# Attention tail rework: the softmax division is folded into the layer norm's epsilon, P·V comes out already transposed, and the Pool loops are unrolled

A Trainium2 kernel in raw Bass, reviewed for correctness before it was run.

## The reference

~~~python
import numpy as np
import jax
import jax.numpy as jnp
def _softmax(x, axis=-1):
    return jax.nn.softmax(x, axis=axis)
def _gelu(x):
    return jax.nn.gelu(x, approximate=True)
def _silu(x):
    return jax.nn.silu(x)
def _sigmoid(x):
    return jax.nn.sigmoid(x)
def _layernorm(x, axis=-1, eps=1e-05):
    m = jnp.mean(x, axis=axis, keepdims=True)
    v = jnp.var(x, axis=axis, keepdims=True)
    return (x - m) / jnp.sqrt(v + eps)
def _scatter_add(tgt, idx, src, axis=0):
    return tgt.at[idx].add(src)
def _segment_sum(src, seg, n):
    return jax.ops.segment_sum(src, seg, n)
kernel_name = 'mk_sandwich_d1_jaxref_r4_2899e7'
def setup_inputs(seed: int=0):
    np.random.seed(seed)
    _w = jnp.asarray
    def _L0_attn_setup():
        import jax, jax.numpy as jnp
        import numpy as np
        B, S, DIM, HD = (64, 200, 256, 128)
        BASE = 10000.0
        def _rope(t, cos, sin):
            tr = t[..., 0::2]
            ti = t[..., 1::2]
            rr = tr * cos - ti * sin
            ri = tr * sin + ti * cos
            return jnp.stack([rr, ri], axis=-1).reshape(t.shape)
        key = jax.random.key(seed)
        ks = jax.random.split(key, 5)
        x = jax.random.normal(ks[0], (B, S, DIM), jnp.float32)
        si = DIM ** (-0.5)
        so = HD ** (-0.5)
        wq = jax.random.normal(ks[1], (HD, DIM), jnp.float32) * si
        wk = jax.random.normal(ks[2], (HD, DIM), jnp.float32) * si
        wv = jax.random.normal(ks[3], (HD, DIM), jnp.float32) * si
        wo = jax.random.normal(ks[4], (DIM, HD), jnp.float32) * so
        return {'x': x, 'wq': wq, 'wk': wk, 'wv': wv, 'wo': wo}
    _L0_attn_in = _L0_attn_setup()
    def _L0_ffn_setup():
        import jax, jax.numpy as jnp
        import numpy as np
        EPS = 1e-09
        RMS_EPS = 1e-06
        TOP_K = 2
        LOOPS = 2
        def _rmsnorm(x, w):
            var = jnp.mean(x * x, axis=-1, keepdims=True)
            return x * jax.lax.rsqrt(var + RMS_EPS) * w
        def _swiglu(x, w1, w3, w2):
            h = jax.nn.silu(x @ w1) * (x @ w3)
            return h @ w2
        key = jax.random.key(seed)
        ks = jax.random.split(key, 5)
        B, S, D, F, E = (4, 512, 256, 512, 8)
        z = jax.random.normal(ks[0], (B, S, D), dtype=jnp.float32)
        norm_w = jnp.ones((D,), dtype=jnp.float32)
        router_w = jax.random.normal(ks[1], (D, E), dtype=jnp.float32) * 0.02
        w1 = jax.random.normal(ks[2], (E, D, F), dtype=jnp.float32) * 0.02
        w3 = jax.random.normal(ks[3], (E, D, F), dtype=jnp.float32) * 0.02
        w2 = jax.random.normal(ks[4], (E, F, D), dtype=jnp.float32) * 0.02
        return {'z': z, 'norm_w': norm_w, 'router_w': router_w, 'w1': w1, 'w3': w3, 'w2': w2}
    _L0_ffn_in = _L0_ffn_setup()
    _d = {'L0_attn_x': _L0_attn_in['x'], 'L0_attn_wq': _L0_attn_in['wq'], 'L0_attn_wk': _L0_attn_in['wk'], 'L0_attn_wv': _L0_attn_in['wv'], 'L0_attn_wo': _L0_attn_in['wo'], 'L0_ffn_norm_w': _L0_ffn_in['norm_w'], 'L0_ffn_router_w': _L0_ffn_in['router_w'], 'L0_ffn_w1': _L0_ffn_in['w1'], 'L0_ffn_w3': _L0_ffn_in['w3'], 'L0_ffn_w2': _L0_ffn_in['w2']}
    _x0 = _d['L0_attn_x']
    _d['L0_attn_x'] = jax.random.normal(jax.random.fold_in(jax.random.key(seed), 1), (2, 2048, 256), dtype=_x0.dtype)
    del _x0
    return _d
def reference(L0_attn_x, L0_attn_wq, L0_attn_wk, L0_attn_wv, L0_attn_wo, L0_ffn_norm_w, L0_ffn_router_w, L0_ffn_w1, L0_ffn_w3, L0_ffn_w2):
    def _L0_attn_ref(x, wq, wk, wv, wo):
        import jax, jax.numpy as jnp
        import numpy as np
        B, S, DIM, HD = (64, 200, 256, 128)
        BASE = 10000.0
        def _rope(t, cos, sin):
            tr = t[..., 0::2]
            ti = t[..., 1::2]
            rr = tr * cos - ti * sin
            ri = tr * sin + ti * cos
            return jnp.stack([rr, ri], axis=-1).reshape(t.shape)
        hd = wq.shape[0]
        seq = x.shape[1]
        q = jnp.einsum('bsd,hd->bsh', x, wq)
        k = jnp.einsum('bsd,hd->bsh', x, wk)
        v = jnp.einsum('bsd,hd->bsh', x, wv)
        inv_freq = 1.0 / BASE ** (jnp.arange(0, hd, 2, dtype=jnp.float32) / hd)
        t = jnp.arange(seq - 1, dtype=jnp.float32)
        ang = t[:, None] * inv_freq[None, :]
        cos, sin = (jnp.cos(ang), jnp.sin(ang))
        apply_rope = lambda z: jnp.concatenate([z[:, :1], _rope(z[:, 1:], cos, sin)], axis=1)
        q = apply_rope(q)
        k = apply_rope(k)
        scale = float(np.sqrt(hd))
        w = jax.nn.softmax(jnp.einsum('bqh,bkh->bqk', q, k) / scale, axis=-1)
        out = jnp.einsum('bqk,bkh->bqh', w, v)
        return jnp.einsum('bsh,dh->bsd', out, wo)
    def _L0_ffn_ref(z, norm_w, router_w, w1, w3, w2):
        import jax, jax.numpy as jnp
        import numpy as np
        EPS = 1e-09
        RMS_EPS = 1e-06
        TOP_K = 2
        LOOPS = 2
        def _rmsnorm(x, w):
            var = jnp.mean(x * x, axis=-1, keepdims=True)
            return x * jax.lax.rsqrt(var + RMS_EPS) * w
        def _swiglu(x, w1, w3, w2):
            h = jax.nn.silu(x @ w1) * (x @ w3)
            return h @ w2
        B, S, D = z.shape
        E = router_w.shape[-1]
        T = B * S
        for _ in range(LOOPS):
            z_norm = _rmsnorm(z, norm_w)
            logits = z_norm @ router_w
            scores = jax.nn.softmax(logits, axis=-1)
            topk_vals, topk_idx = jax.lax.top_k(scores, TOP_K)
            topk_vals = topk_vals / (jnp.sum(topk_vals, axis=-1, keepdims=True) + EPS)
            cw = jnp.sum(jax.nn.one_hot(topk_idx, E, dtype=z.dtype) * topk_vals[..., None], axis=-2)
            flat_z = z_norm.reshape(T, D)
            flat_cw = cw.reshape(T, E)
            mixed = jnp.zeros((T, D), dtype=z.dtype)
            for e in range(E):
                mixed = mixed + flat_cw[:, e:e + 1] * _swiglu(flat_z, w1[e], w3[e], w2[e])
            z = z + mixed.reshape(B, S, D)
        return z
    x = L0_attn_x
    x = x + _layernorm(_L0_attn_ref(_layernorm(x, axis=-1), L0_attn_wq, L0_attn_wk, L0_attn_wv, L0_attn_wo), axis=-1)
    x = x + _layernorm(_L0_ffn_ref(_layernorm(x, axis=-1), L0_ffn_norm_w, L0_ffn_router_w, L0_ffn_w1, L0_ffn_w3, L0_ffn_w2), axis=-1)
    return x
_drawn_inputs = setup_inputs
def setup_inputs(seed=0):
    import zlib
    import numpy as np
    out = dict(_drawn_inputs(seed))
    spreads = {'L0_ffn_norm_w': (1.0, 0.6)}
    factors = {'L0_ffn_router_w': 4.253, 'L0_ffn_w1': 3.705, 'L0_ffn_w3': 3.655, 'L0_ffn_w2': 3.656}
    for name, (base, spread) in spreads.items():
        noise = np.random.default_rng([zlib.crc32(name.encode()), seed]).standard_normal(out[name].shape)
        drawn = base * np.exp(spread * noise) if base else spread * noise
        out[name] = jnp.asarray(drawn.astype(out[name].dtype))
    for name, factor in factors.items():
        out[name] = (out[name] * factor).astype(out[name].dtype)
    return out
~~~

## The kernel before

This version passed the check below.

Parts that the change does not touch are left out, as marked.

~~~python
from contextlib import ExitStack
import concourse.bass as bass
import numpy as np
from concourse import mybir
ALU = mybir.AluOpType
ACT = mybir.ActivationFunctionType
AX = mybir.AxisListType
F32 = mybir.dt.float32
F16 = mybir.dt.float16
I32 = mybir.dt.int32
U32 = mybir.dt.uint32
ABSMAX = bass.bass_isa.ReduceOp.absmax
P = 128
B, S, D, HD = 2, 2048, 256, 128
NE, FF, LOOPS = 8, 512, 2
DC, FC = D // P, FF // P
NT = S // P
PAIRS = NT // 2
KB = S // 512
TILES = 2 * S // P + NE - 1
ROWS = TILES * P
ZW = D + 2
UNROLL = 3
AHEAD = 4
GROUP = 512
NG = (2 * DC * FF + FC * D) // GROUP
SPLITS = 2
EW = NG * 2 * GROUP
LN_EPS, RMS_EPS, GATE_EPS = 1e-5, 1e-6, 1e-9
W_EXP = 9
X_SCALE = 2.0**11
QKV_SCALE = 2.0**-15
P_SCALE = 2.0**14
ARENA = 17776
EXP_BITS = 0x7F800000
ROPE_BASE = 10000.0
def rope_table():
    inv = np.float32(1.0) / np.float32(ROPE_BASE) ** (np.arange(0, HD, 2, dtype=np.float32) / np.float32(HD))
    ang = np.arange(S - 1, dtype=np.float32)[:, None] * inv[None, :]
    cos = np.concatenate([np.ones((1, HD // 2), np.float32), np.cos(ang)])
    sin = np.concatenate([np.zeros((1, HD // 2), np.float32), np.sin(ang)])
    return (np.stack([cos, sin, cos], axis=1) * np.float32(QKV_SCALE)).astype(np.float32)
def sandwich_kernel(nc, x, wq, wk, wv, wo, norm_w, router_w, w1, w3, w2, rope, out, sorted_rows, expert_rows, token_rows):
    with ExitStack() as ctx:
        def sb(name, shape, dt=F32):
            return ctx.enter_context(nc.sbuf_tensor(name, shape, dt))
        def sem(name):
            return ctx.enter_context(nc.semaphore(name))
# ... lines 49 to 131 left out
        probs = take(S)
        pT = take(2 * S // 2).bitcast(F16).rearrange("p (l s) -> p l s", l=2)
        qkT = take(2 * 2 * S // 2).bitcast(F16).rearrange("p (l m s) -> p l m s", l=2, m=2)
        v_sb = take(NT * 2 * HD // 2).bitcast(F16)
        v_tiles = v_sb.rearrange("p (t l h) -> p t l h", t=NT, l=2)
        tab = take(NT * 3 * HD // 2)
        first_hot_p = tab[:, 0 : NT * P].bitcast(F16)
        first_hot_t = tab[:, NT * P : NT * P + NT * TILES].bitcast(F16)
        shared = take(2 * 2 * 2 * HD)
        rot = shared.rearrange("p (u m n) -> p u m n", u=2, m=2)
        o_tok, o_part = shared[:, 0:HD], shared[:, HD : 2 * HD]
        oT = shared[:, 2 * HD : 2 * HD + P].bitcast(F16).rearrange("p (l t) -> p l t", l=2)
        y_norm = shared[:, 2 * HD + P : 2 * HD + P + D]
        qk_tok = take(2 * 2 * HD).rearrange("p (u n) -> p u n", u=2)
        xn = take(2 * D).rearrange("p (u d) -> p u d", u=2)
        first_row, first_split = xn[:, 0, :], xn[:, 1, :].bitcast(F16)
        xT = take(2 * 2 * D // 2).bitcast(F16).rearrange("p (l u c t) -> p l u c t", l=2, u=2, c=DC)
        w_tmp = take(GROUP)
        attn_raw = probs[:, 0 : 4 * D].rearrange("p (m n) -> p m n", m=4)
        wqkvT = take(DC * 2 * 3 * HD // 2).bitcast(F16).rearrange("p (c l n) -> p c l n", c=DC, l=2)
        woT = take(2 * D // 2).bitcast(F16).rearrange("p (l n) -> p l n", l=2)
        stats = take(NT * 6).rearrange("p (t k) -> p t k", t=NT)
        mean_x = take(NT)
        rstd_x = take(NT)
        shift_x = take(NT)
        tmp_x = take(4 * NT).rearrange("p (k t) -> p k t", k=4)
        row_max = take(2)
        neg_max = take(1)
        row_sum = take(2)
        row_rec = take(1)
        y_stats = take(6)
        y_mv = take(2)
        y_var = take(1)
        y_negmean = take(1)
        y_rstd = take(1)
        y_shift = take(1)
        psum_s = ctx.enter_context(nc.psum_tensor("psum_s", [P, S], F32))
        psum_t = [ctx.enter_context(nc.psum_tensor(f"psum_t{i}", [P, 512], F32)) for i in range(2)]
        psum_o = ctx.enter_context(nc.psum_tensor("psum_o", [P, 512], F32))
        psum_y = ctx.enter_context(nc.psum_tensor("psum_y", [P, 512], F32))
        C = NT * NE
        psum_z = (psum_o[:, :], psum_t[0][:, :])
        psum_l = (psum_y[:, 0:C], psum_t[1][:, 0:C])
        psum_r = (psum_y[:, C : 3 * C], psum_y[:, 0 : 2 * C])
        token_sums = (psum_s[:, 0:512], psum_t[0][:, :])
        s_x = [sem(f"x_loaded{i}") for i in range(4)]
# ... lines 178 to 213 left out
        s_negmax = sem("neg_max_ready")
        s_exp = sem("probs_ready")
        s_tp = sem("probs_turned")
        s_p_hi = sem("pT_hi")
        s_p_lo = sem("pT_lo")
        s_pv = sem("weighted_values_ready")
        s_sum = sem("row_sum_ready")
        s_rec = sem("row_rec_ready")
        s_o_part = sem("o_part_ready")
        s_o = sem("o_ready")
        s_to = sem("o_turned")
        s_o_hi = sem("oT_hi")
        s_o_lo = sem("oT_lo")
        s_proj = sem("projection_ready")
        s_ystat = sem("y_stats_ready")
        s_ymv = sem("y_mean_var_ready")
        s_held = sem("waits_held")
        s_held_p = sem("pool_waits_held")
        s_yvar = sem("y_var_ready")
        s_yrstd = sem("y_rstd_ready")
        s_yshift = sem("y_shift_ready")
        s_ynorm = sem("y_norm_ready")
        s_x1 = sem("x1_ready")
        s_fstat = sem("z_statistics")
        s_fvar = sem("z_variance_ready")
# ... lines 239 to 263 left out
        QUADS = NT // slots
        MARKED = 8
        PARTS = 2 * NT // MARKED
# ... lines 267 to 270 left out
        def layer_norm_root(pool, n, h, tiles):
            pool.wait_ge(s_fvar, n)
            nc.gpsimd.tensor_tensor(f_rstd[:, h, tiles], f_var[:, h, tiles], neg_half[:, tiles], ALU.pow).then_inc(s_frstd, 1)
        def rms_root(pool, r):
            pool.wait_ge(s_ms, r + 1)
            nc.gpsimd.tensor_tensor(rms[:, r % B, :], mean_sq[:, r % B, :], neg_half[:, :], ALU.pow).then_inc(s_rms, 1)
# ... lines 277 to 300 left out
        END = len(order) - 1
# ... lines 302 to 307 left out
        def shifted_logits(dve, link, r):
# ... lines 309 to 321 left out
            link(nc.vector.tensor_reduce(tiny[:, 0, :], logit, AX.X, ALU.max))
            nc.vector.tensor_tensor(logit, logit, per_tile(tiny[:, 0, :]), ALU.subtract).then_inc(s_shift, 1)
        def softmax(dve, link, r):
            score = tok_exp(r_score)
# ... lines 326 to 385 left out
        def mark_tiles(hot_t):
            shape = [P, 2 * NT, TILES]
            nc.vector.tensor_tensor(hot_t.rearrange("p (n t) -> p n t", t=TILES), place_tile[:, :].unsqueeze(2).to_broadcast(shape),
                              tile_no[:, :].unsqueeze(1).to_broadcast(shape), ALU.is_equal).then_inc(s_hot_t, 1)
        def mark_lanes(hot_p, first, count):
            for n in range(count):
# ... lines 392 to 438 left out
        def counts(pe, r):
# ... lines 440 to 442 left out
            nc.tensor.matmul(psum_r[r > 0][:, 0:C], before[:, :], r_count, start=True, stop=True)
            nc.tensor.matmul(psum_r[r > 0][:, C : 2 * C], ones[:, :], r_count, start=True, stop=True).then_inc(s_count, 1)
        def copy_zT(act, r, p, half):
            act.wait_ge(s_tz, r * PAIRS + p + 1)
            nc.scalar.activation(zT[:, half, :, :, :].rearrange("p u c t -> p (u c t)"), psum_z[r > 0],
                                 ACT.Copy).then_inc(s_znT, 1)
        def exps(act, r):
            act.wait_ge(s_shift, r + 1)
# ... lines 451 to 485 left out
        def _(pool):
            nc.gpsimd.memset(ident[:, :], 0.0).then_inc(s_const, 1)
            nc.gpsimd.memset(ones[:, :], 1.0).then_inc(s_const, 1)
            nc.gpsimd.memset(neg_half[:, :], -0.5).then_inc(s_const, 1)
# ... lines 490 to 509 left out
            nc.gpsimd.partition_all_reduce(amax_a[:, :], amax_a[:, :], P, ABSMAX).then_inc(s_all_a, 1)
            def rotate(n):
                for u in range(2):
                    pool.wait_ge(s_rot, 2 * n + u + 1)
                    if not (isinstance(n, int) and n == 0):
                        pool.wait_ge(s_tqk, n)
                    c = rot[:, u, 0, :].rearrange("p (m c k) -> p m c k", m=2, c=2)
                    s = rot[:, u, 1, :].rearrange("p (m c k) -> p m c k", m=2, c=2)
                    o = qk_tok[:, u, :].rearrange("p (m c k) -> p m c k", m=2, c=2)
                    nc.gpsimd.tensor_tensor(o[:, :, 0, :], c[:, :, 0, :], s[:, :, 0, :], ALU.subtract)
                    nc.gpsimd.tensor_tensor(o[:, :, 1, :], c[:, :, 1, :], s[:, :, 1, :], ALU.add).then_inc(s_qk, 1)
            def split(group, done):
                if not (isinstance(done, int) and done == 0):
                    pool.wait_ge(s_w_lo, done)
                raw = w_raw[:, bass.ds(group * GROUP, GROUP)]
                scale = scale_g[:, :, :].rearrange("p e g -> p (e g)")[:, bass.ds(group, 1)]
                nc.gpsimd.tensor_tensor(w_tmp, raw, scale.to_broadcast([P, GROUP]), ALU.mult).then_inc(s_w_tmp, 1)
                pool.wait_ge(s_w_tmp, done + 1)
                pool.wait_ge(s_w_hi, group + 1)
                nc.gpsimd.tensor_tensor(w_split[:, bass.ds(group * 2 * GROUP + GROUP, GROUP)], w_tmp,
                                        w_split[:, bass.ds(group * 2 * GROUP, GROUP)], ALU.subtract).then_inc(s_w_lo, 1)
            def normalise(t, splits):
                pool.wait_ge(s_yvar, t + 1)
                nc.gpsimd.tensor_tensor(y_rstd, y_var, neg_half[:, 0:1], ALU.pow).then_inc(s_yrstd, 1)
                pool.wait_ge(s_yrstd, t + 1)
                nc.gpsimd.tensor_tensor(y_shift, y_negmean, y_rstd, ALU.mult).then_inc(s_yshift, 1)
                if splits is not None:
                    split(splits, splits - PAIRS)
                pool.wait_ge(s_ynorm, t + 1)
                nc.gpsimd.tensor_tensor(x_sb[:, tile_of(t)], x_sb[:, tile_of(t)], y_norm, ALU.add).then_inc(s_x1, 1)
                if splits is not None:
                    split(splits + 1, splits + 1 - PAIRS)
            def first_rows(j):
                pool.wait_ge(s_first_row, j + 1)
                if not (isinstance(j, int) and j == 0):
                    pool.wait_ge(s_first_st, 16 * j)
                pool.sem_inc(s_held_p, 1)
                nc.gpsimd.tensor_copy(first_split[:, 0:D], first_row).then_inc(s_first_hi, 1)
                pool.wait_ge(s_first_hi, j + 1)
                nc.gpsimd.tensor_tensor(first_split[:, D : 2 * D], first_row, first_split[:, 0:D],
                                        ALU.subtract).then_inc(s_first_step, 1)
            def row_root(b):
                pool.wait_ge(s_var_x, b + 1)
                nc.gpsimd.tensor_tensor(rstd_x, tmp_x[:, 3, :], neg_half[:, :], ALU.pow).then_inc(s_rstd_x, 1)
            row_root(0)
            for b in range(B):
                n0 = b * PAIRS
                if b:
                    pool.wait_ge(s_scale_f, 1)
                rotate(n0)
                if b:
                    split(0, 0)
                    rms_root(pool, 0)
                with pool.Fori(1, PAIRS) as i:
                    rotate(n0 + i)
                    if b:
                        split(SPLITS * i, i)
                t0 = b * NT
                if b == 0:
                    with pool.Fori(0, NT - 2) as i:
                        normalise(t0 + i, None)
                else:
                    first_rows(0)
                    first_rows(1)
                    normalise(t0, SPLITS * PAIRS)
                    with pool.Fori(1, NT - 2) as i:
                        first_rows(i + 1)
                        normalise(t0 + i, SPLITS * (PAIRS + i))
                    first_rows(NT - 1)
                normalise(t0 + NT - 2, None)
                if b == 0:
                    pool.wait_ge(s_amax_f, 1)
                    nc.gpsimd.partition_all_reduce(amax_f[:, 0:3], amax_f[:, 0:3], P, ABSMAX).then_inc(s_all_f, 1)
                normalise(t0 + NT - 1, None)
                if b == 0:
                    row_root(1)
                    layer_norm_root(pool, 1, 0, slice(0, NT))
        @block.scalar
        def _(act):
            act.wait_ge(s_scale_a, 1)
            act.wait_ge(s_wt, 2)
            for m in range(3):
                src = psum_t[m // 2][:, (m % 2) * D : (m % 2 + 1) * D].rearrange("p (c n) -> p c n", c=DC)
                nc.scalar.activation(wqkvT[:, :, 0, m * HD : (m + 1) * HD], src, ACT.Copy,
                                     scale=scale_a[:, m : m + 1]).then_inc(s_wt_hi, 1)
            nc.scalar.activation(woT[:, 0, :], psum_t[1][:, D : 2 * D], ACT.Copy,
                                 scale=scale_a[:, 3:4]).then_inc(s_wt_hi, 1)
            def x_norm(n, i):
                for u in range(2):
                    if not (isinstance(n, int) and n == 0):
                        act.wait_ge(s_tx, n)
                    nc.scalar.activation(xn[:, u, :], x_sb[:, tile_of(2 * n + u)], ACT.Identity,
                                         bias=shift_x[:, bass.ds(2 * i + u, 1)],
                                         scale=rstd_x[:, bass.ds(2 * i + u, 1)]).then_inc(s_xn, 1)
            def x_hi(n):
                act.wait_ge(s_tx, n + 1)
                nc.scalar.activation(xT[:, 0, :, :, :].rearrange("p u c t -> p (u c t)"), psum_t[0][:, :],
                                     ACT.Copy).then_inc(s_xt_hi, 1)
            def v_hi(n, i):
                for u in range(2):
                    act.wait_ge(s_qkv, 2 * n + u + 1)
                    nc.scalar.activation(v_sb[:, bass.ds((2 * i + u) * 2 * HD, HD)],
                                         psum_s[:, u * 512 + 2 * HD : u * 512 + 3 * HD], ACT.Copy,
                                         scale=QKV_SCALE).then_inc(s_v_hi, 1)
            def qk_hi(n, i):
                act.wait_ge(s_tqk, n + 1)
                nc.scalar.activation(qkT[:, 0, :, bass.ds(i * 2 * P, 2 * P)],
                                     psum_t[1][:, :].rearrange("p (m t) -> p m t", m=2), ACT.Copy).then_inc(s_qk_hi, 1)
            def p_hi(t, g):
                act.wait_ge(s_tp, 4 * t + g + 1)
                nc.scalar.activation(pT[:, 0, g * 512 : (g + 1) * 512], psum_t[g % 2][:, :], ACT.Copy,
                                     scale=P_SCALE).then_inc(s_p_hi, 1)
            def split_hi(group):
                nc.scalar.activation(w_split[:, bass.ds(group * 2 * GROUP, GROUP)], w_raw[:, bass.ds(group * GROUP, GROUP)],
                                     ACT.Copy, scale=scale_g[:, :, :].rearrange("p e g -> p (e g)")[:, bass.ds(group, 1)]
                                     ).then_inc(s_w_hi, 1)
            def split_pair(i):
                if not (isinstance(i, int) and i == 0):
                    act.wait_ge(s_w_lo, i)
                    act.wait_ge(s_w_lo_v, i)
                for g in range(SPLITS):
                    split_hi(SPLITS * i + g)
            def first_row_of(j):
                act.wait_ge(s_first_step, j + 1)
                nc.scalar.activation(first_row, x_sb[:, tile_of(j)], ACT.Identity, bias=less[:, bass.ds(j, 1)],
                                     scale=factor[:, 0, bass.ds(j, 1)]).then_inc(s_first_row, 1)
            def step(t, i, new, turn, fin, norm, split, row=None):
                if turn:
                    p_hi(t - 1, 0)
                    p_hi(t - 1, 1)
                if fin:
                    act.wait_ge(s_pv, t - 1)
                    act.wait_ge(s_rec, t - 1)
                    nc.scalar.activation(o_part, psum_o[:, HD : 2 * HD], ACT.Copy, scale=row_rec).then_inc(s_o_part, 1)
                if norm:
                    act.wait_ge(s_yshift, t - 2)
                    nc.scalar.activation(y_norm, psum_y[:, D : 2 * D], ACT.Identity, bias=y_shift,
                                         scale=y_rstd).then_inc(s_ynorm, 1)
                if split:
                    if isinstance(i, int) and i > NT:
                        act.wait_ge(s_w_lo, PAIRS + SPLITS * (NT - 2))
                        act.wait_ge(s_w_lo_v, PAIRS + SPLITS * (i - NT - 1))
                    else:
                        act.wait_ge(s_w_lo, PAIRS + SPLITS * (i - 3))
                    split_hi(SPLITS * (PAIRS + i - 3))
                if fin:
                    act.wait_ge(s_to, t - 1)
                    nc.scalar.activation(oT[:, 0, :], psum_y[:, 0:P], ACT.Copy).then_inc(s_o_hi, 1)
                if split:
                    split_hi(SPLITS * (PAIRS + i - 3) + 1)
                if row is not None:
                    first_row_of(row)
                if turn:
                    p_hi(t - 1, 2)
                    p_hi(t - 1, 3)
                if new:
                    act.wait_ge(s_negmax, t + 1)
                    for h in range(2):
                        if turn:
                            act.wait_ge(s_tp, 4 * (t - 1) + 2 * h + 2)
                        nc.scalar.activation(probs[:, h * S // 2 : (h + 1) * S // 2],
                                             psum_s[:, h * S // 2 : (h + 1) * S // 2], ACT.Exp, bias=neg_max,
                                             scale=alpha[:, 0:1], accum_out=row_sum[:, h : h + 1]).then_inc(s_exp, 1)
            for b in range(B):
                last = b == B - 1
                n0 = b * PAIRS
                if b == 0:
                    act.wait_ge(s_shift_x, 1)
                    x_norm(n0, 0)
# ... lines 679 to 721 left out
        def _(dve):
            def link(ins):
                dve_steps[0] += 1
                ins.then_inc(s_dve, 1)
                dve.wait_ge(s_dve, dve_steps[0])
            def powers(amax, pow2, scale, signal):
                link(nc.vector.tensor_scalar(amax, amax, 2.0**-60, None, ALU.max))
                link(nc.vector.tensor_scalar(pow2.bitcast(I32), amax.bitcast(I32), EXP_BITS, None, ALU.bitwise_and))
# ... lines 730 to 758 left out
            dve.wait_ge(s_all_a, 1)
            powers(amax_a[:, :], pow_a[:, :], scale_a[:, :], None)
            link(nc.vector.tensor_tensor(alpha[:, :], pow_a[:, 0:1], pow_a[:, 1:2], ALU.mult))
            link(nc.vector.tensor_scalar(alpha[:, :], alpha[:, :], 2.0 ** (-2 * (W_EXP - 4)) / float(np.sqrt(HD)), None, ALU.mult))
            link(nc.vector.tensor_scalar(neg_alpha[:, :], alpha[:, :], -1.0, None, ALU.mult))
            link(nc.vector.tensor_tensor(attn_eps[:, :], scale_a[:, 2:3], scale_a[:, 3:4], ALU.mult))
            link(nc.vector.tensor_scalar(attn_eps[:, :], attn_eps[:, :], X_SCALE * QKV_SCALE, None, ALU.mult))
            link(nc.vector.tensor_tensor(attn_eps[:, :], attn_eps[:, :], attn_eps[:, :], ALU.mult))
            nc.vector.tensor_scalar(attn_eps[:, :], attn_eps[:, :], LN_EPS, None, ALU.mult).then_inc(s_scale_a, 1)
            dve.wait_ge(s_wt_hi, 4)
            for m in range(3):
                src = psum_t[m // 2][:, (m % 2) * D : (m % 2 + 1) * D].rearrange("p (c n) -> p c n", c=DC)
                at = slice(m * HD, (m + 1) * HD)
                nc.vector.scalar_tensor_tensor(wqkvT[:, :, 1, at], src, scale_a[:, m : m + 1], wqkvT[:, :, 0, at],
                                               ALU.mult, ALU.subtract).then_inc(s_wt_lo, 1)
            nc.vector.scalar_tensor_tensor(woT[:, 1, :], psum_t[1][:, D : 2 * D], scale_a[:, 3:4], woT[:, 0, :],
                                           ALU.mult, ALU.subtract).then_inc(s_wt_lo, 1)
            def group_amax(t):
                n = NE * NG // NT
                src = w_raw[:, bass.ds(t * n * GROUP, n * GROUP)].rearrange("p (g k) -> p g k", g=n)
                nc.vector.tensor_reduce(amax_g[:, bass.ds(t * n, n)], src, AX.X, ALU.max,
                                        apply_absolute_value=True).then_inc(s_amax_g, 1)
# ... lines 781 to 809 left out
            def split_lo(n):
                dve.wait_ge(s_w_hi, n + 1)
                nc.vector.scalar_tensor_tensor(w_split[:, bass.ds(n * 2 * GROUP + GROUP, GROUP)],
                                               w_raw[:, bass.ds(n * GROUP, GROUP)],
                                               scale_g[:, :, :].rearrange("p e g -> p (e g)")[:, bass.ds(n, 1)],
                                               w_split[:, bass.ds(n * 2 * GROUP, GROUP)], ALU.mult,
                                               ALU.subtract).then_inc(s_w_lo_v, 1)
            def x_lo(n):
                dve.wait_ge(s_xt_hi, n + 1)
                nc.vector.tensor_tensor(xT[:, 1, :, :, :].rearrange("p u c t -> p (u c t)"), psum_t[0][:, :],
                                        xT[:, 0, :, :, :].rearrange("p u c t -> p (u c t)"), ALU.subtract).then_inc(s_xt_lo, 1)
            def v_and_rotation(n, i, u):
                dve.wait_ge(s_v_hi, 2 * n + u + 1)
# ... lines 823 to 838 left out
            def qk_lo(n, i):
                dve.wait_ge(s_qk_hi, n + 1)
                at = bass.ds(i * 2 * P, 2 * P)
                nc.vector.tensor_tensor(qkT[:, 1, :, at], psum_t[1][:, :].rearrange("p (m t) -> p m t", m=2),
                                        qkT[:, 0, :, at], ALU.subtract).then_inc(s_qk_lo, 1)
            def p_lo(t, g):
                dve.wait_ge(s_p_hi, 4 * t + g + 1)
                at = slice(g * 512, (g + 1) * 512)
                nc.vector.scalar_tensor_tensor(pT[:, 1, at], psum_t[g % 2][:, :], P_SCALE, pT[:, 0, at],
                                               ALU.mult, ALU.subtract).then_inc(s_p_lo, 1)
            def half_max(t, h):
                dve.wait_ge(s_scores, 2 * t + h + 1)
                nc.vector.tensor_reduce(row_max[:, h : h + 1], psum_s[:, h * S // 2 : (h + 1) * S // 2], AX.X,
                                        ALU.max).then_inc(s_max, 1)
            def step(t, new, turn, fin, norm, amax, ready=None):
                if turn:
                    p_lo(t - 1, 0)
                    p_lo(t - 1, 1)
                if fin:
                    dve.wait_ge(s_o_part, t - 1)
                    if norm:
                        dve.wait_ge(s_to, t - 2)
                    nc.vector.scalar_tensor_tensor(o_tok, psum_o[:, 0:HD], row_rec, o_part, ALU.mult,
                                                   ALU.add).then_inc(s_o, 1)
                if turn:
                    dve.wait_ge(s_exp, 2 * t)
                    nc.vector.tensor_scalar(row_sum[:, 0:1], row_sum[:, 0:1], row_sum[:, 1:2], P_SCALE,
                                            ALU.add, ALU.mult).then_inc(s_sum, 1)
                if new:
                    half_max(t, 0)
                if turn:
                    dve.wait_ge(s_sum, t)
                    nc.vector.reciprocal(row_rec, row_sum[:, 0:1]).then_inc(s_rec, 1)
                if fin:
                    dve.wait_ge(s_o_hi, t - 1)
                    nc.vector.tensor_tensor(oT[:, 1, :], psum_y[:, 0:P], oT[:, 0, :], ALU.subtract).then_inc(s_o_lo, 1)
                if new:
                    half_max(t, 1)
                    dve.wait_ge(s_max, 2 * t + 2)
                    nc.vector.scalar_tensor_tensor(neg_max, row_max[:, 0:1], row_max[:, 1:2], neg_alpha[:, 0:1],
                                                   ALU.max, ALU.mult).then_inc(s_negmax, 1)
                if turn:
                    p_lo(t - 1, 2)
                    p_lo(t - 1, 3)
                if fin:
                    dve.wait_ge(s_proj, t - 1)
                    nc.vector.bn_stats(y_stats, psum_y[:, D : 2 * D]).then_inc(s_ystat, 1)
                    dve.wait_ge(s_ystat, t - 1)
                    dve.sem_inc(s_held, 1)
                    nc.vector.bn_aggr(y_mv, y_stats).then_inc(s_ymv, 1)
                    dve.wait_ge(s_ymv, t - 1)
                    nc.vector.tensor_scalar(y_var, y_mv[:, 1:2], attn_eps[:, 0:1], None, ALU.add)
                    nc.vector.tensor_scalar(y_negmean, y_mv[:, 0:1], -1.0, None, ALU.mult).then_inc(s_yvar, 1)
                if amax:
                    group_amax(t)
                if ready is not None:
                    first_stats(dve, 1, ready)
            def first_turn(p):
                if not (isinstance(p, int) and p == 0):
                    dve.wait_ge(s_tz, p)
                for v in range(2):
                    j = 2 * p + v
                    nc.vector.tensor_scalar(z_turn[:, v, :], x_sb[:, tile_of(j)], f_mean[:, 0, bass.ds(j, 1)],
                                            f_rstd[:, 0, bass.ds(j, 1)], ALU.subtract, ALU.mult).then_inc(s_zn, 1)
            def first_routing():
                dve.wait_ge(s_fconst, 3)
# ... lines 905 to 982 left out
        def _(pe):
# ... lines 984 to 1020 left out
            def turn_p(t, g):
                pe.wait_ge(s_exp, 2 * t + g // 2 + 1)
                for k in range(4):
                    kc = 4 * g + k
# ... lines 1025 to 1031 left out
            def step(t, i, new, turn, fin, norm):
                if turn:
                    for g in range(2):
                        if fin:
                            pe.wait_ge(s_p_lo, 4 * t - 6 + g + 1)
                        turn_p(t - 1, g)
                if new:
                    for h in range(2):
                        if turn:
                            pe.wait_ge(s_exp, 2 * t - 1 + h)
                        scores(i, 2 * h)
                        scores(i, 2 * h + 1).then_inc(s_scores, 1)
                if fin:
                    pe.wait_ge(s_o, t - 1)
                    if norm:
                        pe.wait_ge(s_ynorm, t - 2)
                    nc.tensor.transpose(psum_y[:, 0:P], o_tok, ident[:, :]).then_inc(s_to, 1)
                if turn:
                    for g in range(2, 4):
                        pe.wait_ge(s_p_lo, 4 * (t - 1) + g - 1)
                        turn_p(t - 1, g)
                if fin:
                    pe.wait_ge(s_o_lo, t - 1)
                    for k, (lo, lw) in enumerate(((0, 0), (0, 1), (1, 0))):
                        last = nc.tensor.matmul(psum_y[:, D : 2 * D], oT[:, lo, :], woT[:, lw, :], start=(k == 0), stop=(k == 2))
                    last.then_inc(s_proj, 1)
                if turn:
                    if fin:
                        pe.wait_ge(s_o, t - 1)
                    for kc in range(NT):
                        if kc % 4 == 0:
                            pe.wait_ge(s_p_lo, 4 * (t - 1) + kc // 4 + 1)
                        at = slice(kc * P, (kc + 1) * P)
                        nc.tensor.matmul(psum_o[:, 0 : 2 * HD], pT[:, 0, at], v_sb[:, kc * 2 * HD : (kc + 1) * 2 * HD],
                                         start=(kc == 0), stop=False, skip_group_check=True)
                        last = nc.tensor.matmul(psum_o[:, 0:HD], pT[:, 1, at], v_tiles[:, kc, 0, :],
                                                start=False, stop=(kc == NT - 1), skip_group_check=True)
                    last.then_inc(s_pv, 1)
            for b in range(B):
                n0 = b * PAIRS
                if b == 0:
                    turn_x(n0)
                def pair(n, i, before, more):
                    qkv(n)
                    if b == B - 1:
                        if not (isinstance(i, int) and i < 2):
                            logits(pe, 0, i - 2, 0)
                        if before:
# ... lines 1080 to 1156 left out
        GROUPS = TILES // UNROLL
        assert GROUPS * UNROLL == TILES
        STAGED = 18 // UNROLL
        ROW_STEP = 3
        def previous(k, i, u):
            if u:
                return k, i, u - 1
            return (k - 1, GROUPS - 1, UNROLL - 1) if isinstance(i, int) and i == 0 else (k, i - 1, UNROLL - 1)
        def expert_pass(eng, k, group, quad, stage, last, start=None, looped=True):
            group(0, start if k == 0 else None, k == 0, False)
            group(1, lambda u, when: quad(k, 0, u, when), False, False)
# ... lines 1168 to 1188 left out
        def _(sp):
# ... lines 1190 to 1192 left out
            def load_half(k, q, v):
# ... lines 1194 to 1196 left out
                for c in range(2):
                    at = c * S + (q * slots + 2 * v) * P
                    sp.dma_start(halves[:, v, :, c, :],
                                 expert_rows[h][at : at + 2 * P, :].rearrange("(g p) d -> p g d", p=P)).then_inc(s_back[v], 16)
            def store_rows(k, p):
                r = B + k - 1
                sp.wait_ge(s_row_lo, (r - 1) * PAIRS + p + 1)
                at = 2 * p * P
                sp.dma_start(x_split[r % B][at : at + 2 * P, :].rearrange("(v p) d -> p v d", p=P),
                             row_split[:, p % 2, :, :, :].rearrange("p v l d -> p v (l d)")).then_inc(s_row_st[p % 2], 16)
            def turn(n):
                u = n % UNROLL
                if n >= len(order) * TILES:
# ... lines 1210 to 1298 left out
        def _(act):
            def square(r, j, first=False):
# ... lines 1301 to 1303 left out
                nc.scalar.activation(squares, z_aug[:, zrow(r % B * NT + j)], ACT.Square,
                                     accum_out=sum_sq[:, bass.ds(j, 1)]).then_inc(s_sq, 1)
            def row_hi(k, p):
                r = B + k - 1
# ... lines 1308 to 1329 left out
            def experts(k):
                def h_hi(s):
                    act.wait_ge(s_th, s + 1)
                    nc.scalar.activation(hT[:, 0, :, :].rearrange("p c t -> p (c t)"), psum_h, ACT.Copy).then_inc(s_h_hi, 1)
                def silu(s):
                    act.wait_ge(s_a, s + 1)
                    nc.scalar.activation(silu_a, psum_a, ACT.Silu, scale=silu_scale[:, 0:1]).then_inc(s_silu, 1)
                def y_copy(k, i, u):
                    act.wait_ge(s_e, (k * GROUPS + i) * UNROLL + u + 1)
                    if not (k == 0 and isinstance(i, int) and i == 0):
                        act.wait_ge(s_sent[u], 16 * (k * GROUPS + i))
                    nc.scalar.activation(y_row[:, u, :], psum_e, ACT.Copy).then_inc(s_yrow, 1)
                def group(i, join, first, final):
                    for u in range(UNROLL):
                        s = (k * GROUPS + i) * UNROLL + u
# ... lines 1345 to 1358 left out
            for q in range(QUADS):
                act.wait_ge(s_fshift, q + 1)
                for g in range(slots):
                    j = q * slots + g
                    nc.scalar.activation(z_aug[:, zrow(NT + j)], z_aug[:, zrow(NT + j)], ACT.Identity,
                                         bias=f_shift[:, j : j + 1], scale=f_rstd[:, 1, j : j + 1]).then_inc(s_out_t, 1)
        @block2.vector
        def _(dve):
# ... lines 1367 to 1475 left out
            def experts(k):
                def h_lo(s):
                    dve.wait_ge(s_h_hi, s + 1)
                    nc.vector.tensor_tensor(hT[:, 1, :, :].rearrange("p c t -> p (c t)"), psum_h,
                                            hT[:, 0, :, :].rearrange("p c t -> p (c t)"), ALU.subtract).then_inc(s_h_lo, 1)
                def gate(s):
                    dve.wait_ge(s_b, s + 1)
                    dve.wait_ge(s_silu, s + 1)
                    nc.vector.scalar_tensor_tensor(h_row, psum_b, gate_scale[:, 0:1], silu_a, ALU.mult,
                                                   ALU.mult).then_inc(s_h, 1)
                def group(i, join, first, final):
                    for u in range(UNROLL):
                        s = (k * GROUPS + i) * UNROLL + u
# ... lines 1489 to 1507 left out
        def _(pe):
# ... lines 1509 to 1539 left out
            def experts(k):
# ... lines 1541 to 1556 left out
                def outer(n, e):
# ... lines 1558 to 1565 left out
                    last.then_inc(s_e, 1)
                def group(i, join, first, final):
                    if isinstance(i, int) and i == 0:
                        pe.wait_ge(s_eid, k + 1)
# ... lines 1570 to 1589 left out
_INS = ["L0_attn_x", "L0_attn_wq", "L0_attn_wk", "L0_attn_wv", "L0_attn_wo", "L0_ffn_norm_w", "L0_ffn_router_w",
        "L0_ffn_w1", "L0_ffn_w3", "L0_ffn_w2"]
def kernel(**inputs):
# ... lines 1593 to 1597 left out
    for name, a in named:
        arrays[f"in_{name}"] = a
        args.append(nc.dram_tensor(f"in_{name}", a.shape, mybir.dt.from_np(a.dtype), kind="ExternalInput").ap())
    args.append(nc.dram_tensor("out_0", (B, S, D), F32, kind="ExternalOutput").ap())
    args.append([nc.dram_tensor(f"sorted_rows{h}", (ROWS, ZW), F32, kind="Internal").ap() for h in range(B)])
    args.append([nc.dram_tensor(f"expert_rows{h}", (ROWS, D), F32, kind="Internal").ap() for h in range(B)])
    args.append(nc.dram_tensor("token_rows", (2 * S + ROWS, D), F32, kind="Internal").ap())
# ... lines 1605 to 1608 left out
~~~

## The change

Layer norm follows the output projection, so a per-token factor on the attention output cancels apart from epsilon. The change stops dividing by the softmax row sum, accumulates V-transposed times P-transposed straight into `psum_o`, and splits that into the two fp16 halves of `oT` with a fixed `O_SCALE`. Pool then forms epsilon per token as `(row_sum * root_eps)^2` and takes over the variance and shift work from VectorE. The reciprocal, the two partial outputs and the PE transpose of the output go away, and the Pool loops are unrolled so that their addresses are static.

~~~diff
--- before.py
+++ after.py
@@ -30,8 +30,9 @@
 W_EXP = 9
 X_SCALE = 2.0**11
 QKV_SCALE = 2.0**-15
 P_SCALE = 2.0**14
+O_SCALE = 2.0**-24
 ARENA = 17776
 EXP_BITS = 0x7F800000
 ROPE_BASE = 10000.0
 def rope_table():
@@ -138,11 +139,10 @@
         first_hot_p = tab[:, 0 : NT * P].bitcast(F16)
         first_hot_t = tab[:, NT * P : NT * P + NT * TILES].bitcast(F16)
         shared = take(2 * 2 * 2 * HD)
         rot = shared.rearrange("p (u m n) -> p u m n", u=2, m=2)
-        o_tok, o_part = shared[:, 0:HD], shared[:, HD : 2 * HD]
-        oT = shared[:, 2 * HD : 2 * HD + P].bitcast(F16).rearrange("p (l t) -> p l t", l=2)
-        y_norm = shared[:, 2 * HD + P : 2 * HD + P + D]
+        oT = shared[:, 0:P].bitcast(F16).rearrange("p (l t) -> p l t", l=2)
+        y_norm = shared[:, P : P + D]
         qk_tok = take(2 * 2 * HD).rearrange("p (u n) -> p u n", u=2)
         xn = take(2 * D).rearrange("p (u d) -> p u d", u=2)
         first_row, first_split = xn[:, 0, :], xn[:, 1, :].bitcast(F16)
         xT = take(2 * 2 * D // 2).bitcast(F16).rearrange("p (l u c t) -> p l u c t", l=2, u=2, c=DC)
@@ -156,14 +156,14 @@
         shift_x = take(NT)
         tmp_x = take(4 * NT).rearrange("p (k t) -> p k t", k=4)
         row_max = take(2)
         neg_max = take(1)
-        row_sum = take(2)
-        row_rec = take(1)
+        row_sum = take(2 * NT)
+        root_eps = take(1)
+        eps_part = take(1)
         y_stats = take(6)
         y_mv = take(2)
         y_var = take(1)
-        y_negmean = take(1)
         y_rstd = take(1)
         y_shift = take(1)
         psum_s = ctx.enter_context(nc.psum_tensor("psum_s", [P, S], F32))
         psum_t = [ctx.enter_context(nc.psum_tensor(f"psum_t{i}", [P, 512], F32)) for i in range(2)]
@@ -216,20 +216,16 @@
         s_tp = sem("probs_turned")
         s_p_hi = sem("pT_hi")
         s_p_lo = sem("pT_lo")
         s_pv = sem("weighted_values_ready")
-        s_sum = sem("row_sum_ready")
-        s_rec = sem("row_rec_ready")
-        s_o_part = sem("o_part_ready")
-        s_o = sem("o_ready")
-        s_to = sem("o_turned")
         s_o_hi = sem("oT_hi")
         s_o_lo = sem("oT_lo")
         s_proj = sem("projection_ready")
         s_ystat = sem("y_stats_ready")
         s_ymv = sem("y_mean_var_ready")
         s_held = sem("waits_held")
         s_held_p = sem("pool_waits_held")
+        s_eps = sem("row_eps_ready")
         s_yvar = sem("y_var_ready")
         s_yrstd = sem("y_rstd_ready")
         s_yshift = sem("y_shift_ready")
         s_ynorm = sem("y_norm_ready")
@@ -517,32 +513,45 @@
                     s = rot[:, u, 1, :].rearrange("p (m c k) -> p m c k", m=2, c=2)
                     o = qk_tok[:, u, :].rearrange("p (m c k) -> p m c k", m=2, c=2)
                     nc.gpsimd.tensor_tensor(o[:, :, 0, :], c[:, :, 0, :], s[:, :, 0, :], ALU.subtract)
                     nc.gpsimd.tensor_tensor(o[:, :, 1, :], c[:, :, 1, :], s[:, :, 1, :], ALU.add).then_inc(s_qk, 1)
-            def split(group, done):
-                if not (isinstance(done, int) and done == 0):
-                    pool.wait_ge(s_w_lo, done)
-                raw = w_raw[:, bass.ds(group * GROUP, GROUP)]
-                scale = scale_g[:, :, :].rearrange("p e g -> p (e g)")[:, bass.ds(group, 1)]
-                nc.gpsimd.tensor_tensor(w_tmp, raw, scale.to_broadcast([P, GROUP]), ALU.mult).then_inc(s_w_tmp, 1)
-                pool.wait_ge(s_w_tmp, done + 1)
+            splits_done = [0]
+            def split(group):
+                if splits_done[0]:
+                    pool.wait_ge(s_w_lo, splits_done[0])
+                splits_done[0] += 1
+                nc.gpsimd.tensor_scalar(w_tmp, w_raw[:, group * GROUP : (group + 1) * GROUP],
+                                        scale_g[:, :, :].rearrange("p e g -> p (e g)")[:, group : group + 1], None,
+                                        ALU.mult).then_inc(s_w_tmp, 1)
+                pool.wait_ge(s_w_tmp, splits_done[0])
                 pool.wait_ge(s_w_hi, group + 1)
-                nc.gpsimd.tensor_tensor(w_split[:, bass.ds(group * 2 * GROUP + GROUP, GROUP)], w_tmp,
-                                        w_split[:, bass.ds(group * 2 * GROUP, GROUP)], ALU.subtract).then_inc(s_w_lo, 1)
+                nc.gpsimd.tensor_tensor(w_split[:, group * 2 * GROUP + GROUP : (group + 1) * 2 * GROUP], w_tmp,
+                                        w_split[:, group * 2 * GROUP : group * 2 * GROUP + GROUP], ALU.subtract).then_inc(s_w_lo, 1)
             def normalise(t, splits):
+                i = t % NT
+                pool.wait_ge(s_exp, 2 * t + 2)
+                if t:
+                    pool.wait_ge(s_yvar, t)
+                nc.gpsimd.tensor_scalar(eps_part, row_sum[:, 2 * i : 2 * i + 1], row_sum[:, 2 * i + 1 : 2 * i + 2],
+                                        root_eps[:, 0:1], ALU.add, ALU.mult).then_inc(s_eps, 1)
+                pool.wait_ge(s_eps, 2 * t + 1)
+                nc.gpsimd.tensor_tensor(eps_part, eps_part, eps_part, ALU.mult).then_inc(s_eps, 1)
+                pool.wait_ge(s_eps, 2 * t + 2)
+                pool.wait_ge(s_ymv, t + 1)
+                nc.gpsimd.tensor_tensor(y_var, eps_part, y_mv[:, 1:2], ALU.add).then_inc(s_yvar, 1)
                 pool.wait_ge(s_yvar, t + 1)
                 nc.gpsimd.tensor_tensor(y_rstd, y_var, neg_half[:, 0:1], ALU.pow).then_inc(s_yrstd, 1)
                 pool.wait_ge(s_yrstd, t + 1)
-                nc.gpsimd.tensor_tensor(y_shift, y_negmean, y_rstd, ALU.mult).then_inc(s_yshift, 1)
+                nc.gpsimd.tensor_scalar(y_shift, y_mv[:, 0:1], y_rstd[:, 0:1], -1.0, ALU.mult, ALU.mult).then_inc(s_yshift, 1)
                 if splits is not None:
-                    split(splits, splits - PAIRS)
+                    split(splits)
                 pool.wait_ge(s_ynorm, t + 1)
                 nc.gpsimd.tensor_tensor(x_sb[:, tile_of(t)], x_sb[:, tile_of(t)], y_norm, ALU.add).then_inc(s_x1, 1)
                 if splits is not None:
-                    split(splits + 1, splits + 1 - PAIRS)
+                    split(splits + 1)
             def first_rows(j):
                 pool.wait_ge(s_first_row, j + 1)
-                if not (isinstance(j, int) and j == 0):
+                if j:
                     pool.wait_ge(s_first_st, 16 * j)
                 pool.sem_inc(s_held_p, 1)
                 nc.gpsimd.tensor_copy(first_split[:, 0:D], first_row).then_inc(s_first_hi, 1)
                 pool.wait_ge(s_first_hi, j + 1)
@@ -555,29 +564,23 @@
             for b in range(B):
                 n0 = b * PAIRS
                 if b:
                     pool.wait_ge(s_scale_f, 1)
-                rotate(n0)
-                if b:
-                    split(0, 0)
-                    rms_root(pool, 0)
-                with pool.Fori(1, PAIRS) as i:
+                for i in range(PAIRS):
                     rotate(n0 + i)
                     if b:
-                        split(SPLITS * i, i)
+                        split(SPLITS * i)
+                        if i == 0:
+                            rms_root(pool, 0)
                 t0 = b * NT
                 if b == 0:
-                    with pool.Fori(0, NT - 2) as i:
+                    for i in range(NT - 1):
                         normalise(t0 + i, None)
                 else:
                     first_rows(0)
-                    first_rows(1)
-                    normalise(t0, SPLITS * PAIRS)
-                    with pool.Fori(1, NT - 2) as i:
+                    for i in range(NT - 1):
                         first_rows(i + 1)
-                        normalise(t0 + i, SPLITS * (PAIRS + i))
-                    first_rows(NT - 1)
-                normalise(t0 + NT - 2, None)
+                        normalise(t0 + i, SPLITS * (PAIRS + i) if i < NT - 2 else None)
                 if b == 0:
                     pool.wait_ge(s_amax_f, 1)
                     nc.gpsimd.partition_all_reduce(amax_f[:, 0:3], amax_f[:, 0:3], P, ABSMAX).then_inc(s_all_f, 1)
                 normalise(t0 + NT - 1, None)
@@ -638,24 +641,22 @@
                     p_hi(t - 1, 0)
                     p_hi(t - 1, 1)
                 if fin:
                     act.wait_ge(s_pv, t - 1)
-                    act.wait_ge(s_rec, t - 1)
-                    nc.scalar.activation(o_part, psum_o[:, HD : 2 * HD], ACT.Copy, scale=row_rec).then_inc(s_o_part, 1)
+                    if norm:
+                        act.wait_ge(s_proj, t - 2)
+                    nc.scalar.activation(oT[:, 0, :], psum_o[:, 0:P], ACT.Copy, scale=O_SCALE).then_inc(s_o_hi, 1)
                 if norm:
                     act.wait_ge(s_yshift, t - 2)
-                    nc.scalar.activation(y_norm, psum_y[:, D : 2 * D], ACT.Identity, bias=y_shift,
+                    nc.scalar.activation(y_norm, psum_y[:, 0:D], ACT.Identity, bias=y_shift,
                                          scale=y_rstd).then_inc(s_ynorm, 1)
                 if split:
                     if isinstance(i, int) and i > NT:
                         act.wait_ge(s_w_lo, PAIRS + SPLITS * (NT - 2))
                         act.wait_ge(s_w_lo_v, PAIRS + SPLITS * (i - NT - 1))
                     else:
                         act.wait_ge(s_w_lo, PAIRS + SPLITS * (i - 3))
                     split_hi(SPLITS * (PAIRS + i - 3))
-                if fin:
-                    act.wait_ge(s_to, t - 1)
-                    nc.scalar.activation(oT[:, 0, :], psum_y[:, 0:P], ACT.Copy).then_inc(s_o_hi, 1)
                 if split:
                     split_hi(SPLITS * (PAIRS + i - 3) + 1)
                 if row is not None:
                     first_row_of(row)
@@ -668,9 +669,9 @@
                         if turn:
                             act.wait_ge(s_tp, 4 * (t - 1) + 2 * h + 2)
                         nc.scalar.activation(probs[:, h * S // 2 : (h + 1) * S // 2],
                                              psum_s[:, h * S // 2 : (h + 1) * S // 2], ACT.Exp, bias=neg_max,
-                                             scale=alpha[:, 0:1], accum_out=row_sum[:, h : h + 1]).then_inc(s_exp, 1)
+                                             scale=alpha[:, 0:1], accum_out=row_sum[:, bass.ds(2 * i + h, 1)]).then_inc(s_exp, 1)
             for b in range(B):
                 last = b == B - 1
                 n0 = b * PAIRS
                 if b == 0:
@@ -761,11 +762,10 @@
             link(nc.vector.tensor_tensor(alpha[:, :], pow_a[:, 0:1], pow_a[:, 1:2], ALU.mult))
             link(nc.vector.tensor_scalar(alpha[:, :], alpha[:, :], 2.0 ** (-2 * (W_EXP - 4)) / float(np.sqrt(HD)), None, ALU.mult))
             link(nc.vector.tensor_scalar(neg_alpha[:, :], alpha[:, :], -1.0, None, ALU.mult))
             link(nc.vector.tensor_tensor(attn_eps[:, :], scale_a[:, 2:3], scale_a[:, 3:4], ALU.mult))
-            link(nc.vector.tensor_scalar(attn_eps[:, :], attn_eps[:, :], X_SCALE * QKV_SCALE, None, ALU.mult))
-            link(nc.vector.tensor_tensor(attn_eps[:, :], attn_eps[:, :], attn_eps[:, :], ALU.mult))
-            nc.vector.tensor_scalar(attn_eps[:, :], attn_eps[:, :], LN_EPS, None, ALU.mult).then_inc(s_scale_a, 1)
+            nc.vector.tensor_scalar(root_eps, attn_eps[:, :], X_SCALE * QKV_SCALE * P_SCALE * O_SCALE * float(np.sqrt(LN_EPS)), None,
+                                    ALU.mult).then_inc(s_scale_a, 1)
             dve.wait_ge(s_wt_hi, 4)
             for m in range(3):
                 src = psum_t[m // 2][:, (m % 2) * D : (m % 2 + 1) * D].rearrange("p (c n) -> p c n", c=DC)
                 at = slice(m * HD, (m + 1) * HD)
@@ -853,26 +853,14 @@
             def step(t, new, turn, fin, norm, amax, ready=None):
                 if turn:
                     p_lo(t - 1, 0)
                     p_lo(t - 1, 1)
-                if fin:
-                    dve.wait_ge(s_o_part, t - 1)
-                    if norm:
-                        dve.wait_ge(s_to, t - 2)
-                    nc.vector.scalar_tensor_tensor(o_tok, psum_o[:, 0:HD], row_rec, o_part, ALU.mult,
-                                                   ALU.add).then_inc(s_o, 1)
-                if turn:
-                    dve.wait_ge(s_exp, 2 * t)
-                    nc.vector.tensor_scalar(row_sum[:, 0:1], row_sum[:, 0:1], row_sum[:, 1:2], P_SCALE,
-                                            ALU.add, ALU.mult).then_inc(s_sum, 1)
                 if new:
                     half_max(t, 0)
-                if turn:
-                    dve.wait_ge(s_sum, t)
-                    nc.vector.reciprocal(row_rec, row_sum[:, 0:1]).then_inc(s_rec, 1)
                 if fin:
                     dve.wait_ge(s_o_hi, t - 1)
-                    nc.vector.tensor_tensor(oT[:, 1, :], psum_y[:, 0:P], oT[:, 0, :], ALU.subtract).then_inc(s_o_lo, 1)
+                    nc.vector.scalar_tensor_tensor(oT[:, 1, :], psum_o[:, 0:P], O_SCALE, oT[:, 0, :], ALU.mult,
+                                                   ALU.subtract).then_inc(s_o_lo, 1)
                 if new:
                     half_max(t, 1)
                     dve.wait_ge(s_max, 2 * t + 2)
                     nc.vector.scalar_tensor_tensor(neg_max, row_max[:, 0:1], row_max[:, 1:2], neg_alpha[:, 0:1],
@@ -881,15 +869,14 @@
                     p_lo(t - 1, 2)
                     p_lo(t - 1, 3)
                 if fin:
                     dve.wait_ge(s_proj, t - 1)
-                    nc.vector.bn_stats(y_stats, psum_y[:, D : 2 * D]).then_inc(s_ystat, 1)
+                    nc.vector.bn_stats(y_stats, psum_y[:, 0:D]).then_inc(s_ystat, 1)
                     dve.wait_ge(s_ystat, t - 1)
+                    if norm:
+                        dve.wait_ge(s_yshift, t - 2)
                     dve.sem_inc(s_held, 1)
                     nc.vector.bn_aggr(y_mv, y_stats).then_inc(s_ymv, 1)
-                    dve.wait_ge(s_ymv, t - 1)
-                    nc.vector.tensor_scalar(y_var, y_mv[:, 1:2], attn_eps[:, 0:1], None, ALU.add)
-                    nc.vector.tensor_scalar(y_negmean, y_mv[:, 0:1], -1.0, None, ALU.mult).then_inc(s_yvar, 1)
                 if amax:
                     group_amax(t)
                 if ready is not None:
                     first_stats(dve, 1, ready)
@@ -1040,33 +1027,27 @@
                         if turn:
                             pe.wait_ge(s_exp, 2 * t - 1 + h)
                         scores(i, 2 * h)
                         scores(i, 2 * h + 1).then_inc(s_scores, 1)
-                if fin:
-                    pe.wait_ge(s_o, t - 1)
-                    if norm:
-                        pe.wait_ge(s_ynorm, t - 2)
-                    nc.tensor.transpose(psum_y[:, 0:P], o_tok, ident[:, :]).then_inc(s_to, 1)
                 if turn:
                     for g in range(2, 4):
                         pe.wait_ge(s_p_lo, 4 * (t - 1) + g - 1)
                         turn_p(t - 1, g)
                 if fin:
                     pe.wait_ge(s_o_lo, t - 1)
+                    if norm:
+                        pe.wait_ge(s_ynorm, t - 2)
                     for k, (lo, lw) in enumerate(((0, 0), (0, 1), (1, 0))):
-                        last = nc.tensor.matmul(psum_y[:, D : 2 * D], oT[:, lo, :], woT[:, lw, :], start=(k == 0), stop=(k == 2))
+                        last = nc.tensor.matmul(psum_y[:, 0:D], oT[:, lo, :], woT[:, lw, :], start=(k == 0), stop=(k == 2))
                     last.then_inc(s_proj, 1)
                 if turn:
-                    if fin:
-                        pe.wait_ge(s_o, t - 1)
                     for kc in range(NT):
                         if kc % 4 == 0:
                             pe.wait_ge(s_p_lo, 4 * (t - 1) + kc // 4 + 1)
                         at = slice(kc * P, (kc + 1) * P)
-                        nc.tensor.matmul(psum_o[:, 0 : 2 * HD], pT[:, 0, at], v_sb[:, kc * 2 * HD : (kc + 1) * 2 * HD],
-                                         start=(kc == 0), stop=False, skip_group_check=True)
-                        last = nc.tensor.matmul(psum_o[:, 0:HD], pT[:, 1, at], v_tiles[:, kc, 0, :],
-                                                start=False, stop=(kc == NT - 1), skip_group_check=True)
+                        for k, (lv, lp) in enumerate(((0, 0), (0, 1), (1, 0))):
+                            last = nc.tensor.matmul(psum_o[:, 0:P], v_tiles[:, kc, lv, :], pT[:, lp, at],
+                                                    start=(kc == 0 and k == 0), stop=(kc == NT - 1 and k == 2))
                     last.then_inc(s_pv, 1)
             for b in range(B):
                 n0 = b * PAIRS
                 if b == 0:
~~~

## The check

The check is the build for the chip, then a run in the instruction-level simulator with its race detector on. The run must end, and the outputs must be finite and agree with the reference within bounds. The ways it can end:

A. it passes
B. a data race: two accesses to the same memory (SBUF, PSUM or DRAM) that nothing orders, a PSUM bank conflict among them
C. a semaphore race: a wait that different increments can meet, or an increment or clear that is not ordered with a wait and can change what the wait sees
D. deadlock or hang: instructions wait on each other for ever, whether the build finds the cycle, the simulator stops, or the run times out
E. NaN or inf turns up in an output or on the way
F. wrong values: finite, but they differ from the reference by more than the check allows
G. a read of memory that was never written or still holds another tile's data, or an access out of bounds
H. the build refuses the kernel: no space, an operand or instruction that the hardware rules do not allow, or a check of the builder such as low-precision accumulation
I. the chip stops the program with an error

## The review, before the run

**Algebra.** `psum_y` is the true projection times `c * rowsum`, where c is `scale_a2 * scale_a3 * X_SCALE * QKV_SCALE * P_SCALE * O_SCALE`. `root_eps` is c·sqrt(LN_EPS), so `eps_part` squared is the right epsilon. The three products `((0, 0), (0, 1), (1, 0))` as (lv, lp) match the old hi/hi, lo-v and lo-p terms. The output is [HD, tokens], which is the layout `oT` needs as stationary operand.

**Range.** Stored v is roughly 128 times v, and the row sum lies between 1 and 2048. `oT` is therefore about rowsum·o/8: near 0.5 typically and below about 2^11 at the extreme. That fits fp16, and the low half keeps about 2^-25 absolute.

**`psum_o`.** PE writes it at the end of step t. ACT reads it after `s_pv`, then DVE after `s_o_hi`. PE passes `pe.wait_ge(s_o_lo, t - 1)` before the next P·V, so the removed `s_o` wait is covered.

**`oT`.** ACT waits `s_proj, t - 2` before overwriting, and DVE follows through `s_o_hi`. Safe.

**`psum_y`.** The projection waits `s_ynorm, t - 2`, which implies that `bn_stats` of that tile has been read. It now shares columns 0:128 with `psum_l[0]`. Batch 0 logits need `f_rstd` from `layer_norm_root`, which Pool issues after `normalise(15)`, so `y_norm` has finished. The first projection of batch 1 waits on DVE's `s_o_lo`, as before.

**`neg_max`.** DVE lost `dve.wait_ge(s_exp, 2 * t)`, which used to protect ACT's bias read. `half_max(t, 1)` waits `s_scores` 2t+2, and PE issues those scores only after `s_exp` reaches 2t. Still ordered.

**`y_mv`.** Pool now reads it. DVE waits `s_yshift, t - 2` before `bn_aggr` of tile t-2, so tile t-3's readers are done. Tile 16 has no such wait, but it lies behind `row_root(1)` and the whole batch-1 chain.

**`row_sum`.** There are two columns per tile, written at `2 * i + h`. Pool reads after `s_exp` 2t+2. Columns are reused only in the next batch.

**`root_eps`.** DVE's `s_scale_a`, ACT's wait on it, and `s_exp` order it before Pool's read.

**`shared` overlay.** `oT` and `y_norm` now sit at 0:384, all in rotation slot u=0. Before, `y_norm` at 384:640 also touched u=0, so the same chain through `row_root(1)` protects it.

**Counts.** `s_eps` gains two per tile, waited at 2t+1 and 2t+2. `splits_done` is 8 after the pairs and 8+2i entering `normalise(i)`, equal to the old `splits - PAIRS`. The unrolled order of `rotate`, `first_rows` and `normalise` is the same, and splits stop at i=13.

**Deadlock.** ACT step t waits `s_yshift` for tile t-3. That needs DVE's step t-1 `bn_aggr`, which needs PE's step t-1 projection, which needs ACT's step t-1 `y_norm`. DVE's new wait at step t needs only ACT work up to step t-1. In batch 0 DVE's last such wait is for tile 14, before Pool's `s_amax_f` wait. There is no cycle.

**Space.** The visible takes sum to 17634 before and 17664 after, against `ARENA` 17776. Eight PSUM banks are used, as before.

**Build.** Pool `tensor_scalar` with [P,1] fp32 scalars uses static addresses. Removing `skip_group_check` is sound because each P·V group is contiguous over one region.

**Least trusted.** `accum_out=row_sum[:, bass.ds(2 * i + h, 1)]` relies on the unshown ACT calls passing the in-batch index. The split arithmetic (`i - 3`, `i > NT`) implies that they do, and `sum_sq[:, bass.ds(j, 1)]` already uses the same form. References to removed semaphores in unshown lines are the other unknown.

A 85%, B 4%, C 1%, D 3%, E 1%, F 2%, G 1%, H 3%, I 0%.

Forecast: A

## The result

The version passed the check. It also gave the right result on a Trainium2 chip.

## Why

The version passed the check and was right on a chip. No run with a part left out is shown, so every slip below is not run.

**Numbers.** The old code divided by `row_sum * P_SCALE`. The new code leaves that factor in and multiplies by `O_SCALE`, so the projection is the old one times `row_sum * P_SCALE * O_SCALE`. `root_eps` carries `X_SCALE * QKV_SCALE * P_SCALE * O_SCALE * float(np.sqrt(LN_EPS))`. Pool adds the two half sums, multiplies by `root_eps` and squares, which gives the matching epsilon. A factor missing from `root_eps` would have mis-sized epsilon. Without `O_SCALE`, by the review's estimate, `psum_o` would be near 2^21 times row sum times output, beyond fp16.

**`row_sum`.** Exp of tile t is in ACT's step t, while Pool reads the sums in `normalise(t)`. Within a batch that stands behind `normalise(t - 1)`, which waits for a `y_norm` that ACT runs in step t+2. ACT does not wait for that read before the next exp, so the old two columns could have been overwritten. `take(2 * NT)` gives each tile of a batch its own pair, and Pool waits `s_exp, 2 * t + 2`. The columns come round again only in batch 1, behind `row_root(1)`.

**`neg_max`.** DVE lost `dve.wait_ge(s_exp, 2 * t)`. In step t, PE runs `pe.wait_ge(s_exp, 2 * t - 1 + h)` before its scores, so the second half needs `s_exp` at 2t. `half_max(t, 1)` waits for that half, and only then does DVE rewrite `neg_max`. Both exps that read the old bias are therefore done.

**`psum_o` and `oT`.** ACT reads `psum_o`. DVE waits `s_o_hi`, so the two readers of the bank do not overlap. PE waits `s_o_lo, t - 1` in the projection, which stands before the next P·V in code order. That wait replaces the removed `s_o`. ACT's `act.wait_ge(s_proj, t - 2)` keeps `oT` until the earlier projection has read it.

**`psum_y`.** PE's `pe.wait_ge(s_ynorm, t - 2)` moved from the removed transpose to the projection. ACT's `y_norm` follows `s_yshift`, Pool's work follows `s_ymv`, and `bn_aggr` follows `bn_stats`. One wait therefore covers both earlier readers. Losing it with the transpose would have let PE overwrite a live projection.

**`y_mv` and deadlock.** Pool now reads `y_mv`, and DVE gained `dve.wait_ge(s_yshift, t - 2)`. Just before, in code order, DVE waits `s_proj, t - 1`. PE signals that only after `s_ynorm, t - 2`, and ACT signals that only after its own `s_yshift, t - 2`. The new wait is already met when DVE reaches it, so it cannot add a cycle.

**Counts.** The pairs make 8 Pool splits and 14 calls of `normalise` make 28, 36 in all. ACT waits for `PAIRS + SPLITS * (NT - 2)`, which is 8 + 28. `s_eps` gains two per tile, matching the waits at 2t+1 and 2t+2. Unrolled, `i < NT - 2` stops the splits after i = 13, as the old loop did.

**P·V.** The three products write one region, `psum_o[:, 0:P]`, with one start and one stop, so the group needs no `skip_group_check`.

**Not settled.** Lines left out hold the ACT calls that pass `i`, and the batch-1 readers of `psum_l` and `psum_r`. The pass says they agree; it does not show how. Nor is the margin of the values shown.

## On a chip

The Trainium skill, "GPSIMD Engine Reference", says consecutive Pool instructions are not a barrier between the eight cores. Here the code waits on `s_eps`, `s_yvar` and `s_yrstd` between the dependent steps, which work per partition, and the chip's result was right.

## The review in hindsight

The forecast was right. The step that decided it was asking, for removed waits such as those on `s_o` and `s_exp`, what else they had protected. The removed `s_ymv` wait on DVE, which also kept `y_stats` from the next `bn_stats`, was not traced; `s_proj, t - 1` covers it by way of `s_ynorm`, `s_yshift` and `s_ymv`. For `neg_max` the review found "PE issues those scores only after `s_exp` reaches 2t", an edge that no changed line states. The sum of the visible takes, 17664 against 17776, and the split count also hold.

Two steps were looser than needed. "It now shares columns 0:128 with psum_l[0]" is true of the projection, but the removed transpose already wrote `psum_y[:, 0:P]`, so the overlap itself is not new; its writer and readers changed.

The deadlock step argued through earlier ACT steps. A shorter proof was in view: DVE's `s_proj, t - 1` already implies `s_yshift, t - 2` by way of PE's `s_ynorm` wait.

## What to carry to other kernels

When a wait is deleted along with an operation, list every buffer it protected by accident and find the remaining edge for each, through other engines if need be. When a consumer moves to an engine that runs steps later, count how many values are live, give the buffer at least that many slots, and check which edge orders the reuse of each slot. When a division is dropped because a later normalisation cancels it, carry the factor into epsilon, squared where epsilon is added to a variance, and check the range of every narrow format on the way.
